# A change to a kernel

A Trainium2 kernel in raw Bass. Each change is traced through the code before it is run; then its result is given, and at the end why.

## The inputs

The reference program's inputs, by name, type and shape:

~~~text
x: float32 [6250, 128]
src: int32 [106250]
dst: int32 [106250]
edge_attr_16: float32 [106250, 16]
edge_attr_3: float32 [106250, 3]
edge_weight: float32 [106250]
edge_weight1: float32 [106250, 1]
L0_gnn_Wq: float32 [128, 128]
L0_gnn_bq: float32 [128]
L0_gnn_Wk: float32 [128, 128]
L0_gnn_bk: float32 [128]
L0_gnn_Wv: float32 [128, 128]
L0_gnn_bv: float32 [128]
L0_gnn_We1: float32 [128, 1]
L0_gnn_be1: float32 [128]
L0_gnn_We2: float32 [8, 128]
L0_gnn_be2: float32 [8]
L0_gnn_Wo: float32 [128, 128]
L0_gnn_bo: float32 [128]
L0_gnn_ln_g: float32 [128]
L0_gnn_ln_b: float32 [128]
L1_gnn_W_l: float32 [128, 128]
L1_gnn_b_l: float32 [128]
L1_gnn_W_r: float32 [128, 128]
L1_gnn_b_r: float32 [128]
L1_gnn_att: float32 [4, 32]
L1_gnn_bias: float32 [128]
L2_gnn_W: float32 [128, 128]
L2_gnn_att_src: float32 [128]
L2_gnn_att_dst: float32 [128]
L2_gnn_bias: float32 [128]
L2_gnn_gamma: float32 [128]
L2_gnn_beta: float32 [128]
L3_gnn_Wr0: float32 [128, 128]
L3_gnn_br0: float32 [128]
L3_gnn_Ws0: float32 [128, 128]
L3_gnn_Wr1: float32 [128, 128]
L3_gnn_br1: float32 [128]
L3_gnn_Ws1: float32 [128, 128]
~~~

## The kernel

This version passes the check below. Parts that the changes do not touch are left out, as marked.

~~~python
from contextlib import ExitStack, contextmanager
import concourse.bass as bass
from concourse import mybir
P = 128
N = 6250
E = 106250
D = 128
NB = 50
NP = NB * P
G = 7
R = 126
W = G * P
T = R * G
EP = T * P
SLOTS = 3
CB = 5
NC = NB // CB
assert EP >= E + N and NP >= N + P and R % SLOTS == 0 and R % 2 == 0 and NC * CB == NB and NC % 2 == 0
H0, H1 = 8, 4
HB = 50
# ... lines 21 to 30 left out
class Stage:
    def __init__(self, nc, name, stack):
        self.nc, self.name, self.stack, self.sems = nc, name, stack, []
    def sem(self, name):
        s = self.nc.alloc_semaphore(f"{self.name}_{name}")
        self.sems.append(s)
        return s
    def sb(self, name, shape, dt=F32):
        return self.stack.enter_context(self.nc.sbuf_tensor(f"{self.name}_{name}", shape, dt))
# ... lines 40 to 44 left out
        st = Stage(nc, name, stack)
# ... lines 46 to 48 left out
class Chain:
    def __init__(self, eng, sem):
        self.eng, self.sem, self.n = eng, sem, 0
    def __call__(self, ins):
# ... lines 53 to 58 stand in the diff
def per_tile(ap, g=G):
    return ap.rearrange("p (o n) -> p o n", o=1).to_broadcast([ap.shape[0], g, ap.shape[1]])
def group(col, gi, width=1):
    return col[:, bass.ds(gi * (G * width), G * width)]
# ... lines 63 to 67 left out
        sb = lambda n, s, dt=F32: keep.enter_context(nc.sbuf_tensor(f"{name}_{n}", s, dt))
        self.other = sb("other", [P, T], I32)
# ... lines 70 to 77 left out
def constants(nc, keep):
# ... lines 79 to 81 left out
    sb = lambda n, s, dt=F32: keep.enter_context(nc.sbuf_tensor(f"const_{n}", s, dt))
    c.ident, c.ident_bf = sb("ident", [P, P]), sb("ident_bf", [P, P], BF16)
    c.lane, c.column = sb("lane", [P, 1]), sb("column", [P, P])
    c.before, c.after = sb("before", [P, P]), sb("after", [P, P])
    c.ones = sb("ones", [P, P])
    with stage(nc, "constants") as st:
        made, ones_ready, ident_ready, bf_ready = (st.sem(n) for n in ("made", "ones", "ident", "bf"))
        with nc.Block() as block:
# ... lines 90 to 107 left out
            def _(dve):
                dve.wait_ge(ident_ready, 2)
# ... lines 110 to 124 stand in the diff
        ps_counts, ps_sums = st.ps("counts", [P, 512]), st.ps("sums", [P, 512])
        loaded, steps, paid, split = (st.sem(n) for n in ("loaded", "steps", "paid", "split"))
        cleared, hot_ready, hot_used, counted, copied, summed = (
            st.sem(n) for n in ("cleared", "hot_ready", "hot_used", "counted", "copied", "summed"))
        with nc.Block() as block:
            @block.sync
            def _(sp):
                for buf, src in ((key, key_d), (other, other_d), (weight, weight_d), (real, real_d)):
                    sp.dma_start(buf[:], src).then_inc(loaded, 16)
                sp.wait_ge(loaded, 64)
            @block.scalar
            def _(act):
                act.wait_ge(loaded, 64)
# ... lines 138 to 168 stand in the diff
                link(dve.tensor_tensor(upto[:], upto[:], totals[:], ALU.subtract))
                link(dve.tensor_tensor(first[:], upto[:], ps_sums[:, 0:HB], ALU.add))
            @block.tensor
# ... lines 172 to 187 stand in the diff
        same, rank, at = st.sb("same", [P, G, P]), st.sb("rank", [P, 2, G]), st.sb("at", [P, 2, G])
        picked = st.sb("picked", [P, G, HB])
        at_i = st.sb("at_i", [P, 2, G], I32)
        pay_slot = st.sb("pay_slot", [P, 2, G, 4])
        running = st.sb("running", [P, 2, HB])
        ps_lo, ps_key = st.ps("lo", [P, 8, P]), st.ps("key", [P, 8, P])
        ps_run, ps_look = st.ps("run", [P, 512]), st.ps("look", [P, G, 64])
        (spread, keys_read, lo_t_ready, ran, snapped, looked, picked_s, look_read, ranked, placed, staged, slot_free,
         pool_go, at_ready) = (
            st.sem(n) for n in ("spread", "keys_read", "lo_t", "ran", "snapped", "looked", "picked", "look_read",
# ... lines 198 to 217 stand in the diff
                        a = lo_bf[:, col].to_broadcast([P, P])
                        b = hi_bf[:, col].to_broadcast([P, P])
                        pe.matmul(ps_lo[:, j, :], a, c.ident_bf[:], start=True, stop=True)
# ... lines 221 to 227 stand in the diff
                    for j in range(G):
                        k = (s * G + j) % 2
# ... lines 230 to 240 stand in the diff
                    for s in range(2):
                        gi = 2 * i + s
                        act.wait_ge(slot_free, gi + 1)
                        act.copy(pay_slot[:, s].rearrange("p g f -> p (g f)"),
                                 group(pay[:].rearrange("p t f -> p (t f)"), gi, 4)).then_inc(staged, 1)
                        for j in range(G):
                            k = (s * G + j) % 2
                            act.wait_ge(ran, gi * G + (j + 1))
# ... lines 249 to 269 stand in the diff
                    dve.tensor_reduce(at[:, s], picked[:], AX.X, ALU.add).then_inc(picked_s, 1)
                    dve.wait_ge(picked_s, gi + 1)
                    dve.wait_ge(slot_free, gi + 1)
                    dve.tensor_tensor(at_i[:, s], at[:, s], rank[:, s], ALU.add).then_inc(at_ready, 1)
# ... lines 274 to 280 stand in the diff
                    for s in range(2):
                        gi = 2 * i + s
                        pool.wait_ge(staged, gi + 1)
                        pool.wait_ge(at_ready, gi + 1)
                        pool.sem_inc(pool_go, 1)
                        for j in range(G):
                            pool.indirect_dma_start(
                                o.payload, bass.IndirectOffsetOnAxis(ap=at_i[:, s, j:j + 1].bitcast(U32), axis=0),
                                pay_slot[:, s, j, :], None).then_inc(scattered[s], 16)
            @block.sync
            def _(sp):
                sp.sem_inc(slot_free, 2)
                with sp.Fori(0, R // 2) as i:
                    for s in range(2):
                        sp.wait_ge(scattered[s], 16 * G * (i + 1))
                        sp.sem_inc(slot_free, 1)
    with stage(nc, f"rows_{o.name}") as st:
        rows = st.sb("rows", [R, W, 4])
        key, rel = st.sb("key", [R, W]), st.sb("rel", [R, W])
# ... lines 300 to 302 left out
        loaded, steps, based, based2, turned = (st.sem(n) for n in ("loaded", "steps", "based", "based2", "turned"))
# ... lines 304 to 360 left out
        turned, copied = st.sem("turned"), st.sem("copied")
# ... lines 362 to 391 left out
def transpose_weights(nc, c, name, pairs):
    with stage(nc, name) as st:
        ps = st.ps("turn", [P, len(pairs), 512])
        turned, copied = st.sem("turned"), st.sem("copied")
        with nc.Block() as block:
            @block.tensor
            def _(pe):
                for n, (dst, src) in enumerate(pairs):
                    k, m = src.shape
                    pe.transpose(ps[0:m, n, 0:k], src, c.ident[0:k, 0:k]).then_inc(turned, 1)
            @block.vector
            def _(dve):
                for n, (dst, src) in enumerate(pairs):
                    k, m = src.shape
                    dve.wait_ge(turned, n + 1)
                    dve.tensor_copy(dst, ps[0:m, n, 0:k]).then_inc(copied, 1)
                dve.wait_ge(copied, len(pairs))
def node_tables(nc, c, name, x, weight, bias, out_w, tables, dots=None):
    with stage(nc, name) as st:
        xs, xt, y = st.sb("xs", [P, 2, CB, D]), st.sb("xt", [P, 2, CB, D]), st.sb("y", [P, 2, CB, out_w])
        prod, dot = st.sb("prod", [P, CB, D]), st.sb("dot", [P, 2, CB])
        ps_t, ps_y = st.ps("t", [P, 8, P]), st.ps("y", [P, CB, 512])
        xs_ready, turned, xt_ready, multiplied, y_ready, dot_ready, slot_free = (
            st.sem(n) for n in ("xs_ready", "turned", "xt_ready", "multiplied", "y_ready", "dot_ready", "slot_free"))
        stored = [st.sem(f"stored{s}") for s in range(2)]
        n_st = len(tables) + (dots is not None)
# ... lines 418 to 433 stand in the diff
                        pe.wait_ge(xs_ready, n + 1)
                        for q in range(CB):
                            mm = pe.transpose(ps_t[:, q, :], xs[:, s, q, :], c.ident[:])
                        mm.then_inc(turned, 1)
                        pe.wait_ge(xt_ready, n + 1)
                        pe.wait_ge(y_ready, n + 1)
                        for q in range(CB):
                            mm = pe.matmul(ps_y[:, q, 0:out_w], xt[:, s, q, :], weight, start=True, stop=True)
                        mm.then_inc(multiplied, 1)
            @block.vector
            def _(dve):
                dve.sem_inc(y_ready, 1)
# ... lines 446 to 452 stand in the diff
                            dve.tensor_tensor(y[:, s], ps_y[:, :, 0:out_w], per_tile(bias, CB), ALU.add).then_inc(y_ready, 1)
                        if dots is not None:
                            dve.wait_ge(y_ready, n + 2)
                            dve.tensor_tensor(prod[:], y[:, s, :, 0:D], per_tile(dots[0], CB),
                                              ALU.mult).then_inc(dot_ready, 1)
                            dve.wait_ge(dot_ready, 2 * n + 1)
# ... lines 459 to 464 stand in the diff
                        sp.wait_ge(y_ready, n + 2)
                        if dots is not None:
                            sp.wait_ge(dot_ready, 2 * n + 2)
                        for table, c0, w in tables:
                            sp.dma_start(table[bass.ds(n * (CB * P), CB * P), :].rearrange("(q p) d -> p q d", p=P),
                                         y[:, s, :, c0:c0 + w]).then_inc(stored[s], 16)
                        if dots is not None:
                            with nc.allow_non_contiguous_dma(reason="one value per node"):
                                sp.dma_start(dots[1][bass.ds(n * (CB * P), CB * P), :].rearrange("(q p) o -> p (q o)", p=P),
                                             dot[:, s]).then_inc(stored[s], 16)
                    for s in range(2):
                        sp.wait_ge(stored[s], (16 * n_st) * (i + 1))
                        sp.sem_inc(slot_free, 1)
def edge_scores(nc, c, o, name, table, table_w, window, window_w, spill, spill_at, scores, heads, mode, k):
    with stage(nc, name) as st:
# ... lines 480 to 487 left out
        (idx_staged, rel_staged, spread, hot_ready, expanded, consumed, reduced, scored, spill_done, pool_go, multiplied,
         leaked) = (
            st.sem(n) for n in ("idx_staged", "rel_staged", "spread", "hot_ready", "expanded", "consumed", "reduced",
                                "scored", "spill_done", "pool_go", "multiplied", "leaked"))
        gathered, win_loaded, spilled = ([st.sem(f"{n}{s}") for s in range(SLOTS)]
                                         for n in ("gathered", "win_loaded", "spilled"))
        bias_mode = mode == "dot"
        if bias_mode:
            length = st.sb("length", [P, SLOTS, G])
            hidden = st.sb("hidden", [P, G, P])
            ps_len, ps_bias = st.ps("len", [P, 8, P]), st.ps("bias", [P, G, H0])
# ... lines 499 to 511 stand in the diff
                    gi = SLOTS * i + s
                    act.wait_ge(consumed, gi + 1)
                    act.copy(idx[:, s], group(o.other, gi)).then_inc(idx_staged, 1)
                    act.copy(rel[:, s], group(o.rel_bf, gi)).then_inc(rel_staged, 1)
                    if bias_mode:
                        act.copy(length[:, s], group(o.weight, gi)).then_inc(len_staged, 1)
                    _, base = nc.values_load_multi_w_load_instructions(
                        o.base[0:1, bass.ds(gi * 8, 8)], engines=[act.engine], min_val=0, max_val=N,
                        skip_runtime_bounds_check_because="keys are node numbers")
                    with nc.allow_non_contiguous_dma(reason="a row of one value per node"):
                        for j in range(G):
                            act.dma_start(win[:, s, j, :], window[bass.ds(base[j], P), :]).then_inc(win_loaded[s], 16)
                def hidden_layer(i, s):
                    gi = SLOTS * i + s
                    if bias_mode:
                        act.wait_ge(len_spread, gi + 1)
                        act.wait_ge(biased, gi + 1)
                        act.activation(hidden[:], ps_len[:, 0:G, :], ACT.Silu, bias=k["be1"],
# ... lines 530 to 536 stand in the diff
                    for s in range(SLOTS):
                        gi = SLOTS * i + s
                        pool.wait_ge(idx_staged, gi + 1)
                        pool.wait_ge(spill_done, gi + 1)
                        pool.sem_inc(pool_go, 1)
                        for j in range(G):
                            pool.indirect_dma_start(
                                rows[:, s, j, :], None, table,
                                bass.IndirectOffsetOnAxis(ap=idx[:, s, j:j + 1].bitcast(U32), axis=0)
                            ).then_inc(gathered[s], 16)
            @block.sync
            def _(sp):
                sp.sem_inc(spill_done, SLOTS)
# ... lines 550 to 561 left out
            def _(pe):
                def spread_columns(i, s):
# ... lines 564 to 566 left out
                    for j in range(G):
                        mm = pe.matmul(ps_rel[:, j, :], rel[:, s, j:j + 1].to_broadcast([P, P]), c.ident_bf[:],
                                       start=True, stop=True)
                    mm.then_inc(spread, 1)
                    if bias_mode:
                        pe.wait_ge(len_staged, gi + 1)
                        pe.wait_ge(hid_ready, gi + 1)
                        for j in range(G):
                            mm = pe.matmul(ps_len[:, j, :], length[:, s, j:j + 1].to_broadcast([P, P]), c.ident[:],
                                           start=True, stop=True)
                        mm.then_inc(len_spread, 1)
                def expand_windows(i, s):
                    gi = SLOTS * i + s
                    pe.wait_ge(hot_ready, gi + 2)
                    pe.wait_ge(win_loaded[s], (16 * G) * (i + 1))
                    pe.wait_ge(consumed, gi + SLOTS)
                    for j in range(G):
                        mm = pe.matmul(ps_x[:, j, 0:window_w], hot_t[:, s, j, :], win[:, s, j, :], start=True, stop=True)
                    mm.then_inc(expanded, 1)
                    if bias_mode:
                        pe.wait_ge(hid_ready, gi + 2)
                        pe.wait_ge(scored, gi + 1)
                        for j in range(G):
                            mm = pe.matmul(ps_bias[:, j, :], hidden[:, j, :], k["we2t"], start=True, stop=True)
# ... lines 591 to 597 stand in the diff
                    gi = SLOTS * i + s
                    dve.wait_ge(spread, gi + 1)
                    dve.tensor_scalar(hot_t[:, s], ps_rel[:, 0:G, :], c.lane[:, 0:1], None,
                                      ALU.is_equal).then_inc(hot_ready, 1)
                def score(i, s):
# ... lines 603 to 606 left out
                    out = scores[:, bass.ds(gi * (G * heads), G * heads)]
                    if mode == "dot":
                        dve.tensor_tensor(prod[:], ps_x[:, 0:G, :], rows[:, s, :, 0:D], ALU.mult).then_inc(consumed, 1)
                        dve.wait_ge(consumed, gi + (SLOTS + 1))
                        dve.tensor_reduce(red[:], prod[:].rearrange("p g (h d) -> p (g h) d", h=heads),
                                          AX.X, ALU.add).then_inc(reduced, 1)
# ... lines 613 to 617 left out
                    elif mode == "gat2":
                        dve.tensor_tensor(prod[:], ps_x[:, 0:G, :], rows[:, s], ALU.add).then_inc(consumed, 1)
# ... lines 620 to 622 left out
                        dve.tensor_tensor(prod[:], act_m[:], per_tile(k["att"]), ALU.mult).then_inc(multiplied, 1)
                        dve.wait_ge(multiplied, gi + 1)
                        dve.tensor_reduce(out, prod[:].rearrange("p g (h d) -> p (g h) d", h=heads),
                                          AX.X, ALU.add).then_inc(scored, 1)
                    else:
                        dve.tensor_tensor(prod[:], rows[:, s], per_tile(k["att"]), ALU.mult).then_inc(multiplied, 1)
                        dve.wait_ge(multiplied, gi + 1)
                        dve.tensor_reduce(red[:], prod[:], AX.X, ALU.add).then_inc(reduced, 1)
                        dve.wait_ge(reduced, gi + 1)
                        dve.tensor_tensor(act_m[:, 0, 0:G], ps_x[:, 0:G, 0], red[:], ALU.add).then_inc(consumed, 1)
                        dve.wait_ge(consumed, gi + (SLOTS + 1))
                        dve.scalar_tensor_tensor(out, act_m[:, 0, 0:G], 0.2, act_m[:, 0, 0:G],
                                                 ALU.mult, ALU.max).then_inc(scored, 1)
# ... lines 636 to 642 stand in the diff
        rows = st.sb("rows", [P, SLOTS, G, D])
        hot, msg = st.sb("hot", [P, SLOTS, G, P]), st.sb("msg", [P, SLOTS, G, D])
        idx = st.sb("idx", [P, SLOTS, G], I32)
        ps_sum = st.ps("sum", [P, SLOTS, 8, P])
        ready, hot_ready, summed, idx_staged, pool_go = (
            st.sem(n) for n in ("ready", "hot_ready", "summed", "idx_staged", "pool_go"))
        loaded = [st.sem(f"loaded{s}") for s in range(SLOTS)]
        per_slot = 16 * (G if spill is None else 1)
        parts = [acc, st.sb("odd", [P, NP])]
        turns = [(G + 1) // 2, G // 2]
        added = [st.sem("added_even"), st.sem("added_odd")]
        def messages(eng, i, s):
            w = alpha[:, bass.ds((SLOTS * i + s) * (G * heads), G * heads)]
            eng.tensor_tensor(msg[:, s].rearrange("p g (h d) -> p (g h) d", h=heads),
                              rows[:, s].rearrange("p g (h d) -> p (g h) d", h=heads),
                              over_tiles(w, D // heads), ALU.mult).then_inc(ready, 1)
        with nc.Block() as block:
# ... lines 660 to 699 left out
            def _(dve):
                def one_hot(i, s):
                    dve.tensor_tensor(hot[:, s], per_tile(c.column[:]), over_tiles(group(o.rel, SLOTS * i + s), P),
                                      ALU.is_equal).then_inc(hot_ready, 1)
                    if spill is None:
                        dve.wait_ge(loaded[s], per_slot * (i + 1))
                        messages(dve, i, s)
                def add(i, s):
                    gi = SLOTS * i + s
                    _, base = nc.values_load_multi_w_load_instructions(
                        o.base[0:1, bass.ds(gi * 8, 8)], engines=[dve.engine], min_val=0, max_val=N,
                        skip_runtime_bounds_check_because="keys are node numbers")
                    dve.wait_ge(summed, gi + (SLOTS + 1))
                    for j in range(G):
                        at = parts[j % 2][:, bass.ds(base[j], P)]
                        dve.wait_ge(added[j % 2], gi * turns[j % 2] + (j // 2 + 1))
                        dve.tensor_tensor(at, at, ps_sum[:, s, j, :], ALU.add).then_inc(added[j % 2], 1)
                for part, done in zip(parts, added):
# ... lines 718 to 729 stand in the diff
                dve.wait_ge(added[0], R * turns[0] + 2)
            @block.tensor
            def _(pe):
                pe.sem_inc(summed, SLOTS)
                with pe.Fori(0, R // SLOTS) as i:
                    for s in range(SLOTS):
                        gi = SLOTS * i + s
                        pe.wait_ge(hot_ready, gi + 1)
                        pe.wait_ge(ready, gi + (SLOTS + 1))
                        for j in range(G):
                            mm = pe.matmul(ps_sum[:, s, j, :], msg[:, s, j, :], hot[:, s, j, :], start=True, stop=True)
                        mm.then_inc(summed, 1)
def segment_softmax(nc, c, o, name, scores, heads, first):
    with stage(nc, name) as st:
# ... lines 744 to 752 left out
            st.sem(n) for n in ("steps", "turned", "copied", "last_ready", "row_turned", "row_ready", "col_turned",
                                "exp_in", "exp_out", "max_in", "max_t", "max_row", "max_all", "done"))
        n_carry = heads * (2 if first else 4)
        cols = scores[:].rearrange("p (r g h) -> p g h r", g=G, h=heads)
        with nc.Block() as block:
            @block.tensor
            def _(pe):
                for h in range(heads):
                    if h >= 2:
                        pe.wait_ge(copied, h - 1)
                    for t in range(G):
                        mm = pe.transpose(ps_turn[0:R, h % 2, t, :], cols[:, t, h, :], c.ident[:])
                    mm.then_inc(turned, 1)
                if first:
                    for h in range(heads):
                        pe.wait_ge(max_in, 1)
                        mm = pe.transpose(ps_col[0:1, 0:R] if h % 2 else ps_row[0:1, 0:R], col_max[:, h:h + 1],
# ... lines 770 to 825 left out
                    link(dve.tensor_scalar(neg[:], first["real"], BIG, -BIG, ALU.mult, ALU.add))
# ... lines 827 to 876 left out
        steps, turn_ready, sined = st.sem("steps"), st.sem("turn_ready"), st.sem("sined")
# ... lines 878 to 899 left out
def batch_norm_relu(nc, acc, k):
    with stage(nc, "batch_norm") as st:
        sq = st.sb("sq", [P, N])
        m, scale, ss = st.sb("m", [P, 1]), st.sb("scale", [P, 1]), st.sb("ss", [P, 1])
        steps, centred, squared, scaled, out = (st.sem(n) for n in ("steps", "centred", "squared", "scaled", "out"))
        var_ready, rooted = st.sem("var_ready"), st.sem("rooted")
        a = acc[:, 0:N]
        with nc.Block() as block:
# ... lines 908 to 923 left out
            def _(act):
# ... lines 925 to 927 left out
                act.wait_ge(var_ready, 1)
                act.activation(scale[:], m[:], ACT.Sqrt).then_inc(rooted, 1)
# ... lines 930 to 932 left out
def node_update(nc, c, name, acc, x, mode, k):
    with stage(nc, name) as st:
        at, xs, xt = (st.sb(n, [P, 2, CB, D]) for n in ("at", "xs", "xt"))
        h, y, z = st.sb("h", [P, CB, D]), st.sb("y", [P, CB, D]), st.sb("z", [P, 2, CB, D])
        stats, mv = st.sb("stats", [P, CB, 6]), st.sb("mv", [P, CB, 2])
        ve, inverse, rs = st.sb("ve", [P, CB]), st.sb("inverse", [P, CB]), st.sb("rs", [P, CB])
        var_ready, rs_ready, stats_go = st.sem("var_ready"), st.sem("rs_ready"), st.sem("stats_go")
        ps_y, ps_t = st.ps("y", [P, 2, 8, P]), st.ps("t", [P, 2, 8, P])
# ... lines 941 to 946 stand in the diff
        n_norms = {"attend": 2, "plain": 1, "conv": 0, "last": 1}[mode]
        n_steps = {"attend": 5, "plain": 1 + (k.get("b") is not None), "conv": 3, "last": 3}[mode] + n_norms * (2 * CB + 3)
# ... lines 949 to 967 stand in the diff
                    for s in range(2):
                        n = 2 * i + s
                        pe.wait_ge(at_ready, n + 1)
                        if own:
                            pe.wait_ge(xs_ready, n + 1)
                            for q in range(CB):
                                mm = pe.transpose(ps_t[:, s, q, :], xs[:, s, q, :], c.ident[:])
                            mm.then_inc(turned, 1)
                            pe.wait_ge(xt_ready, n + 1)
                        for q in range(CB):
                            out_q = ps_y[:, s, q, :]
                            if mode == "plain":
                                mm = pe.transpose(out_q, at[:, s, q, :], c.ident[:])
                            elif mode == "attend":
                                mm = pe.matmul(out_q, at[:, s, q, :], k["w"], start=True, stop=True)
                            else:
                                pe.matmul(out_q, at[:, s, q, :], k["wr"], start=True, stop=False)
                                mm = pe.matmul(out_q, xt[:, s, q, :], k["ws"], start=False, stop=True)
                        mm.then_inc(multiplied, 1)
            @block.vector
            def _(dve):
                dve.sem_inc(slot_free, 2)
                with dve.Fori(0, NC // 2) as i:
                    for s in range(2):
                        n = 2 * i + s
                        count, norms = [0], [0]
                        def link(*several):
                            for ins in several:
                                count[0] += 1
                                ins.then_inc(steps, 1)
                            dve.wait_ge(steps, n * n_steps + count[0])
                        def layer_norm(dst, src):
# ... lines 1000 to 1005 left out
                            dve.wait_ge(rs_ready, n * n_norms + norms[0])
# ... lines 1007 to 1010 left out
                        dve.wait_ge(multiplied, n + 1)
# ... lines 1012 to 1014 left out
                        if mode == "attend":
                            link(dve.tensor_tensor(y[:], product, xb, ALU.add))
                            layer_norm(h[:], y[:])
                            link(dve.tensor_tensor(y[:], h[:], per_tile(k["g"], CB), ALU.mult))
                            link(dve.tensor_tensor(h[:], y[:], per_tile(k["be"], CB), ALU.add))
                            link(dve.tensor_tensor(y[:], h[:], xb, ALU.add))
                            layer_norm(xb, y[:])
                        elif mode == "plain":
# ... lines 1023 to 1042 stand in the diff
                            sp.wait_ge(z_ready, n + 1)
                            sp.dma_start(store[bass.ds(n * (CB * P), CB * P), :].rearrange("(q p) d -> p q d", p=P),
# ... lines 1045 to 1051 stand in the diff
        dram = lambda n, s: nc.dram_tensor(n, s, F32).ap()
        c = constants(nc, keep)
# ... lines 1054 to 1065 stand in the diff
            we1, be1, be2 = lsb("we1", [P, 1]), lsb("be1", [P, 1]), lsb("be2", [P, H0])
            bo, ln_g, ln_b = lsb("bo", [P, D]), lsb("ln_g", [P, D]), lsb("ln_b", [P, D])
# ... lines 1068 to 1081 left out
            cutoff(nc, by_src, cut)
            edge_scores(nc, c, by_src, "scores0", kv_table, 2 * D, q_table, D, spill, D, scores, H0, "dot",
                        {"we1": we1[:, 0:1], "be1": be1[:, 0:1], "we2t": we2t[:]})
            segment_softmax(nc, c, by_src, "softmax0", scores, H0,
                            {"real": by_src.real[:], "cut": cut[:], "be2": be2})
# ... lines 1087 to 1093 stand in the diff
        h_w, att_src, att_dst = sb("h_w", [P, D]), sb("att_src", [P, D]), sb("att_dst", [P, D])
        bias2, gamma, beta = sb("bias2", [P, 1]), sb("gamma", [P, 1]), sb("beta", [P, 1])
        conv_w, conv_b = sb("conv_w", [P, 4, D]), sb("conv_b", [P, 2, D])
        column = lambda v: v.rearrange("(d o) -> d o", o=1)
# ... lines 1098 to 1136 left out
        rows, real = st.sb("rows", [R, W, 4]), st.sb("real", [R, W])
# ... lines 1138 to 1185 left out
~~~

## The check

Each version is built for the chip and then run in the instruction-level simulator with its race detector on. The run must end, and the outputs must be finite and agree with the reference within bounds. A version can fail by a data race, a semaphore race, a deadlock, NaN or inf, wrong values, a read of memory that it has not written, or a refusal by the build. The simulator fills memory that was never written with NaN and refuses most reads of bytes that still belong to an earlier tile.

## Change 1, to the kernel above

~~~diff
--- before.py
+++ after.py
@@ -53,6 +53,18 @@
         self.n += 1
         ins.then_inc(self.sem, 1)
         self.eng.wait_ge(self.sem, self.n)
+def pipelined(eng, rounds, slots, prepare, finish):
+    def steps(i, more):
+        for s in range(slots):
+            if s + 1 < slots:
+                prepare(i, s + 1)
+            elif more:
+                prepare(i + 1, 0)
+            finish(i, s)
+    prepare(0, 0)
+    with eng.Fori(0, rounds - 1) as i:
+        steps(i, True)
+    steps(rounds - 1, False)
 def over_tiles(ap, inner):
     g = ap.shape[1]
     return ap.rearrange("p (g o) -> p g o", o=1).to_broadcast([ap.shape[0], g, inner])
@@ -110,15 +122,16 @@
                 dve.tensor_copy(c.ident_bf[:], c.ident[:]).then_inc(bf_ready, 1)
                 dve.wait_ge(bf_ready, 1)
     return c
-def sort_edges(nc, c, o, key_d, other_d, weight_d, real_d):
+def sort_edges(nc, c, o, key_d, other_d, weight_d, real_d, counts, counted_before, count_next=None):
     with stage(nc, f"load_{o.name}") as st:
         key, other = st.sb("key", [P, T], I32), st.sb("other", [P, T], I32)
         weight, real = st.sb("weight", [P, T]), st.sb("real", [P, T])
         bits = st.sb("bits", [P, T], I32)
-        key_f, lo, hi = st.sb("key_f", [P, T]), st.sb("lo", [P, T]), st.sb("hi", [P, T])
-        lo_bf, hi_bf = st.sb("lo_bf", [P, T], BF16), st.sb("hi_bf", [P, T], BF16)
+        lo_bf, hi, hi_bf = (st.sb(n, [P, T], BF16) for n in ("lo_bf", "hi", "hi_bf"))
         pay = st.sb("pay", [P, T, 4])
-        counts, totals = st.sb("counts", [P, HB]), st.sb("totals", [P, HB])
+        totals = st.sb("totals", [P, HB])
+        if count_next is not None:
+            next_lo, next_hi = st.sb("next_lo", [P, T], BF16), st.sb("next_hi", [P, T], BF16)
         upto, first = st.sb("upto", [P, HB]), st.sb("first", [P, HB])
         one_lo, one_hi = st.sb("one_lo", [P, 2, G, P], BF16), st.sb("one_hi", [P, 2, G, HB], BF16)
         zero = st.sb("zero", [P, P], BF16)
@@ -138,31 +151,37 @@
                 for f, buf in enumerate((key, other, weight, real)):
                     act.copy(pay[:, :, f], buf[:]).then_inc(paid, 1)
                 act.wait_ge(paid, 4)
-                act.wait_ge(counted, 1)
-                act.copy(counts[:], ps_counts[:, 0:HB]).then_inc(copied, 1)
-                act.wait_ge(copied, 1)
+                if not counted_before:
+                    act.wait_ge(counted, 1)
+                    act.copy(counts[:], ps_counts[:, 0:HB]).then_inc(copied, 1)
+                    act.wait_ge(copied, 1)
             @block.vector
             def _(dve):
                 link = Chain(dve, steps)
                 dve.memset(zero[:], 0.0).then_inc(cleared, 1)
                 dve.wait_ge(loaded, 64)
-                link(dve.tensor_copy(key_f[:], key[:]))
                 link(dve.tensor_single_scalar(bits[:], key[:], P - 1, ALU.bitwise_and))
-                link(dve.tensor_copy(lo[:], bits[:]))
                 link(dve.tensor_copy(lo_bf[:], bits[:]))
                 link(dve.tensor_single_scalar(bits[:], key[:], 7, ALU.arith_shift_right))
                 link(dve.tensor_copy(hi[:], bits[:]))
                 link(dve.tensor_scalar(hi_bf[:], hi[:], float(P), None, ALU.mult))
-                dve.sem_inc(hot_used, 2)
-                with dve.Fori(0, R // 2) as i:
-                    for s in range(2):
-                        gi = 2 * i + s
-                        dve.wait_ge(hot_used, gi + 1)
-                        dve.tensor_tensor(one_lo[:, s], per_tile(c.column[:]), over_tiles(group(lo, gi), P),
-                                          ALU.is_equal).then_inc(hot_ready, 1)
-                        dve.tensor_tensor(one_hi[:, s], per_tile(c.column[:, 0:HB]), over_tiles(group(hi, gi), HB),
-                                          ALU.is_equal).then_inc(hot_ready, 1)
-                dve.wait_ge(hot_ready, 2 * R)
+                dve.wait_ge(paid, 4)
+                if count_next is not None:
+                    link(dve.tensor_single_scalar(bits[:], other[:], P - 1, ALU.bitwise_and))
+                    link(dve.tensor_copy(next_lo[:], bits[:]))
+                    link(dve.tensor_single_scalar(bits[:], other[:], 7, ALU.arith_shift_right))
+                    link(dve.tensor_copy(next_hi[:], bits[:]))
+                if not counted_before:
+                    dve.sem_inc(hot_used, 2)
+                    with dve.Fori(0, R // 2) as i:
+                        for s in range(2):
+                            gi = 2 * i + s
+                            dve.wait_ge(hot_used, gi + 1)
+                            dve.tensor_tensor(one_lo[:, s], per_tile(c.column[:]), over_tiles(group(lo_bf, gi), P),
+                                              ALU.is_equal).then_inc(hot_ready, 1)
+                            dve.tensor_tensor(one_hi[:, s], per_tile(c.column[:, 0:HB]), over_tiles(group(hi, gi), HB),
+                                              ALU.is_equal).then_inc(hot_ready, 1)
+                    dve.wait_ge(hot_ready, 2 * R)
                 dve.wait_ge(summed, 1)
                 link(dve.tensor_copy(totals[:], ps_sums[:, 64:64 + HB]))
                 link(dve.tensor_tensor_scan(upto[:], c.ones[:, 0:HB], totals[:], 0.0, ALU.mult, ALU.add))
@@ -172,16 +191,17 @@
             def _(pe):
                 pe.wait_ge(cleared, 1)
                 pe.matmul(ps_counts[:, 0:HB], zero[:], zero[:, 0:HB], start=True, stop=True, skip_group_check=True)
-                with pe.Fori(0, R // 2) as i:
-                    for s in range(2):
-                        gi = 2 * i + s
-                        pe.wait_ge(hot_ready, 2 * gi + 2)
-                        for j in range(G):
-                            mm = pe.matmul(ps_counts[:, 0:HB], one_lo[:, s, j, :], one_hi[:, s, j, :],
-                                           start=False, stop=True, skip_group_check=True)
-                        mm.then_inc(hot_used, 1)
-                pe.matmul(ps_sums[:, 448:450], zero[:], zero[:, 0:2], start=True, stop=True).then_inc(counted, 1)
-                pe.wait_ge(copied, 1)
+                if not counted_before:
+                    with pe.Fori(0, R // 2) as i:
+                        for s in range(2):
+                            gi = 2 * i + s
+                            pe.wait_ge(hot_ready, 2 * gi + 2)
+                            for j in range(G):
+                                mm = pe.matmul(ps_counts[:, 0:HB], one_lo[:, s, j, :], one_hi[:, s, j, :],
+                                               start=False, stop=True, skip_group_check=True)
+                            mm.then_inc(hot_used, 1)
+                    pe.matmul(ps_sums[:, 448:450], zero[:], zero[:, 0:2], start=True, stop=True).then_inc(counted, 1)
+                    pe.wait_ge(copied, 1)
                 pe.matmul(ps_sums[:, 0:HB], c.after[:], counts[:], start=True, stop=True)
                 pe.matmul(ps_sums[:, 64:64 + HB], c.ones[:], counts[:], start=True, stop=True).then_inc(summed, 1)
         one_lo_t = st.sb("one_lo_t", [P, 2, G, P])
@@ -198,20 +218,14 @@
                                 "ranked", "placed", "staged", "slot_free", "pool_go", "at_ready"))
         hot2_ready = st.sem("hot2_ready")
         scattered = [st.sem(f"scattered{s}") for s in range(2)]
-        def pipelined(eng, prepare, finish):
-            prepare(0, 0)
-            with eng.Fori(0, R // 2 - 1) as i:
-                prepare(2 * i + 1, 1)
-                finish(2 * i, 0)
-                prepare(2 * i + 2, 0)
-                finish(2 * i + 1, 1)
-            prepare(R - 1, 1)
-            finish(R - 2, 0)
-            finish(R - 1, 1)
+        if count_next is not None:
+            next_one_lo, next_one_hi = st.sb("next_one_lo", [P, 2, G, P], BF16), st.sb("next_one_hi", [P, 2, G, HB], BF16)
+            next_ready, next_copied = st.sem("next_ready"), st.sem("next_copied")
         with nc.Block() as block:
             @block.tensor
             def _(pe):
-                def spread_keys(gi, s):
+                def spread_keys(i, s):
+                    gi = 2 * i + s
                     pe.wait_ge(keys_read, gi + 1)
                     for j in range(G):
                         col = bass.ds(gi * G + j, 1)
@@ -221,7 +235,8 @@
                         pe.matmul(ps_key[:, j, :], a, c.ident_bf[:], start=True, stop=False)
                         mm = pe.matmul(ps_key[:, j, :], b, c.ident_bf[:], start=False, stop=True)
                     mm.then_inc(spread, 1)
-                def look_up(gi, s):
+                def look_up(i, s):
+                    gi = 2 * i + s
                     pe.wait_ge(lo_t_ready, gi + 1)
                     pe.wait_ge(hot2_ready, 2 * gi + 2)
                     pe.wait_ge(look_read, gi + 1)
@@ -230,11 +245,18 @@
                         pe.wait_ge(snapped, gi * G + (j + 1))
                         pe.matmul(ps_run[:, 0:HB], one_lo[:, s, j, :], one_hi[:, s, j, :], start=False, stop=True,
                                   skip_group_check=True).then_inc(ran, 1)
+                        if count_next is not None:
+                            if j == 0:
+                                pe.wait_ge(next_ready, 2 * gi + 2)
+                            pe.matmul(ps_counts[:, 0:HB], next_one_lo[:, s, j, :], next_one_hi[:, s, j, :], start=False,
+                                      stop=True, skip_group_check=True)
                         pe.matmul(ps_look[:, j, 0:HB], one_lo_t[:, s, j, :], running[:, k, :],
                                   start=True, stop=True).then_inc(looked, 1)
+                if count_next is not None:
+                    pe.matmul(ps_counts[:, 0:HB], zero[:], zero[:, 0:HB], start=True, stop=True, skip_group_check=True)
                 pe.matmul(ps_run[:, 0:HB], c.ident[:], first[:], start=True, stop=True,
                           skip_group_check=True).then_inc(ran, 1)
-                pipelined(pe, spread_keys, look_up)
+                pipelined(pe, R // 2, 2, spread_keys, look_up)
             @block.scalar
             def _(act):
                 with act.Fori(0, R // 2) as i:
@@ -249,21 +271,28 @@
                             act.copy(running[:, k, :], ps_run[:, 0:HB]).then_inc(snapped, 1)
             @block.vector
             def _(dve):
-                def compare(gi, s):
-                    dve.tensor_tensor(one_lo[:, s], per_tile(c.column[:]), over_tiles(group(lo, gi), P),
+                def compare(i, s):
+                    gi = 2 * i + s
+                    dve.tensor_tensor(one_lo[:, s], per_tile(c.column[:]), over_tiles(group(lo_bf, gi), P),
                                       ALU.is_equal).then_inc(hot2_ready, 1)
                     dve.tensor_tensor(one_hi[:, s], per_tile(c.column[:, 0:HB]), over_tiles(group(hi, gi), HB),
                                       ALU.is_equal).then_inc(hot2_ready, 1)
+                    if count_next is not None:
+                        dve.tensor_tensor(next_one_lo[:, s], per_tile(c.column[:]), over_tiles(group(next_lo, gi), P),
+                                          ALU.is_equal).then_inc(next_ready, 1)
+                        dve.tensor_tensor(next_one_hi[:, s], per_tile(c.column[:, 0:HB]),
+                                          over_tiles(group(next_hi, gi), HB), ALU.is_equal).then_inc(next_ready, 1)
                     dve.wait_ge(spread, gi + 1)
                     dve.tensor_scalar(one_lo_t[:, s], ps_lo[:, 0:G, :], c.lane[:, 0:1], None,
                                       ALU.is_equal).then_inc(lo_t_ready, 1)
                     for j in range(G):
-                        dve.scalar_tensor_tensor(same[:, j, :], ps_key[:, j, :], key_f[:, bass.ds(gi * G + j, 1)],
+                        dve.scalar_tensor_tensor(same[:, j, :], ps_key[:, j, :], pay[:, bass.ds(gi * G + j, 1), 0],
                                                  c.before[:], ALU.is_equal, ALU.mult,
                                                  accum_out=rank[:, s, j:j + 1]).then_inc(ranked, 1)
                     dve.wait_ge(ranked, gi * G + G)
                     dve.sem_inc(keys_read, 1)
-                def place(gi, s):
+                def place(i, s):
+                    gi = 2 * i + s
                     dve.wait_ge(looked, gi * G + G)
                     dve.tensor_tensor(picked[:], one_hi[:, s], ps_look[:, :, 0:HB], ALU.mult).then_inc(look_read, 1)
                     dve.wait_ge(look_read, gi + 2)
@@ -274,7 +303,10 @@
                     dve.wait_ge(at_ready, gi + 1)
                 dve.sem_inc(keys_read, 1)
                 dve.sem_inc(look_read, 1)
-                pipelined(dve, compare, place)
+                pipelined(dve, R // 2, 2, compare, place)
+                if count_next is not None:
+                    dve.tensor_copy(count_next[:], ps_counts[:, 0:HB]).then_inc(next_copied, 1)
+                    dve.wait_ge(next_copied, 1)
             @block.gpsimd
             def _(pool):
                 with pool.Fori(0, R // 2) as i:
@@ -418,16 +450,16 @@
         with nc.Block() as block:
             @block.scalar
             def _(act):
-                act.sem_inc(slot_free, 2)
                 with act.Fori(0, NC // 2) as i:
                     for s in range(2):
                         n = 2 * i + s
-                        act.wait_ge(slot_free, n + 1)
+                        act.wait_ge(multiplied, n + 1)
                         act.copy(xs[:, s], x[:, bass.ds(n * CB, CB), :]).then_inc(xs_ready, 1)
                         act.wait_ge(turned, n + 1)
                         act.copy(xt[:, s], ps_t[:, 0:CB, :]).then_inc(xt_ready, 1)
             @block.tensor
             def _(pe):
+                pe.sem_inc(multiplied, 2)
                 with pe.Fori(0, NC // 2) as i:
                     for s in range(2):
                         n = 2 * i + s
@@ -446,7 +478,8 @@
                 with dve.Fori(0, NC // 2) as i:
                     for s in range(2):
                         n = 2 * i + s
-                        dve.wait_ge(multiplied, n + 1)
+                        dve.wait_ge(multiplied, n + 3)
+                        dve.wait_ge(slot_free, n + 1)
                         if bias is None:
                             dve.tensor_copy(y[:, s], ps_y[:, :, 0:out_w]).then_inc(y_ready, 1)
                         else:
@@ -459,6 +492,7 @@
                             dve.tensor_reduce(dot[:, s], prod[:], AX.X, ALU.add).then_inc(dot_ready, 1)
             @block.sync
             def _(sp):
+                sp.sem_inc(slot_free, 2)
                 with sp.Fori(0, NC // 2) as i:
                     for s in range(2):
                         n = 2 * i + s
@@ -499,13 +533,6 @@
             len_staged, len_spread, hid_ready, biased = (
                 st.sem(n) for n in ("len_staged", "len_spread", "hid_ready", "biased"))
         with nc.Block() as block:
-            def staggered(eng, prepare, finish):
-                with eng.Fori(0, R // SLOTS) as i:
-                    prepare(i, 0)
-                    for s in range(1, SLOTS):
-                        prepare(i, s)
-                        finish(i, s - 1)
-                    finish(i, SLOTS - 1)
             @block.scalar
             def _(act):
                 def columns_and_windows(i, s):
@@ -530,7 +557,7 @@
                                        scale=k["we1"]).then_inc(hid_ready, 1)
                 if bias_mode:
                     act.sem_inc(hid_ready, 1)
-                staggered(act, columns_and_windows, hidden_layer)
+                pipelined(act, R // SLOTS, SLOTS, columns_and_windows, hidden_layer)
             @block.gpsimd
             def _(pool):
                 with pool.Fori(0, R // SLOTS) as i:
@@ -591,7 +618,7 @@
                         mm.then_inc(biased, 1)
                 if bias_mode:
                     pe.sem_inc(biased, 1)
-                staggered(pe, spread_columns, expand_windows)
+                pipelined(pe, R // SLOTS, SLOTS, spread_columns, expand_windows)
             @block.vector
             def _(dve):
                 def one_hot(i, s):
@@ -636,7 +663,7 @@
                 dve.sem_inc(consumed, SLOTS)
                 dve.sem_inc(hot_ready, 1)
                 dve.sem_inc(scored, 1)
-                staggered(dve, one_hot, score)
+                pipelined(dve, R // SLOTS, SLOTS, one_hot, score)
                 dve.wait_ge(scored, R + 1)
 def weighted_sum(nc, c, o, name, acc, alpha, heads, spill=None, table=None):
     with stage(nc, name) as st:
@@ -718,12 +745,7 @@
                     dve.memset(part[:], 0.0).then_inc(done, 1)
                 if spill is None:
                     dve.sem_inc(ready, SLOTS)
-                with dve.Fori(0, R // SLOTS) as i:
-                    one_hot(i, 0)
-                    for s in range(1, SLOTS):
-                        one_hot(i, s)
-                        add(i, s - 1)
-                    add(i, SLOTS - 1)
+                pipelined(dve, R // SLOTS, SLOTS, one_hot, add)
                 for done, n in zip(added, turns):
                     dve.wait_ge(done, R * n + 1)
                 dve.tensor_tensor(acc[:], acc[:], parts[1][:], ALU.add).then_inc(added[0], 1)
@@ -941,6 +963,7 @@
         at_ready, xs_ready, turned, xt_ready, multiplied, steps, slot_free, z_ready = (
             st.sem(n) for n in ("at_ready", "xs_ready", "turned", "xt_ready", "multiplied", "steps", "slot_free",
                                 "z_ready"))
+        z_free = st.sem("z_free")
         stored = [st.sem(f"stored{s}") for s in range(2)]
         own = mode in ("conv", "last")
         store = {"conv": k.get("table"), "last": k.get("out")}.get(mode)
@@ -949,19 +972,21 @@
         with nc.Block() as block:
             @block.scalar
             def _(act):
-                with act.Fori(0, NC // 2) as i:
-                    for s in range(2):
-                        n = 2 * i + s
-                        act.wait_ge(slot_free, n + 1)
-                        act.copy(at[:, s].rearrange("p q d -> p (q d)"),
-                                 acc[:, bass.ds(n * (CB * P), CB * P)]).then_inc(at_ready, 1)
-                        if own:
-                            act.copy(xs[:, s], k["own"][:, bass.ds(n * CB, CB), :]).then_inc(xs_ready, 1)
-                            act.wait_ge(turned, n + 1)
-                            act.copy(xt[:, s], ps_t[:, s, 0:CB, :]).then_inc(xt_ready, 1)
-                        for l in range(n_norms):
-                            act.wait_ge(var_ready, n * n_norms + (l + 1))
-                            act.activation(rs[:], inverse[:], ACT.Sqrt).then_inc(rs_ready, 1)
+                def operands(i, s):
+                    n = 2 * i + s
+                    act.wait_ge(slot_free, n + 1)
+                    act.copy(at[:, s].rearrange("p q d -> p (q d)"),
+                             acc[:, bass.ds(n * (CB * P), CB * P)]).then_inc(at_ready, 1)
+                    if own:
+                        act.copy(xs[:, s], k["own"][:, bass.ds(n * CB, CB), :]).then_inc(xs_ready, 1)
+                        act.wait_ge(turned, n + 1)
+                        act.copy(xt[:, s], ps_t[:, s, 0:CB, :]).then_inc(xt_ready, 1)
+                def roots(i, s):
+                    n = 2 * i + s
+                    for l in range(n_norms):
+                        act.wait_ge(var_ready, n * n_norms + (l + 1))
+                        act.activation(rs[:], inverse[:], ACT.Sqrt).then_inc(rs_ready, 1)
+                pipelined(act, NC // 2, 2, operands, roots)
             @block.tensor
             def _(pe):
                 with pe.Fori(0, NC // 2) as i:
@@ -1023,20 +1048,22 @@
                             link(dve.tensor_tensor(y[:], product, xb, ALU.add))
                             layer_norm(xb, y[:])
                         elif mode == "conv":
+                            dve.wait_ge(z_free, n + 1)
                             link(dve.tensor_scalar(k["nodes"][:, bass.ds(n * CB, CB), :], product, 0.0, None, ALU.max))
                             link(dve.tensor_scalar(z[:, s], product, 0.0, None, ALU.max))
                             dve.sem_inc(z_ready, 1)
                         else:
+                            dve.wait_ge(z_free, n + 1)
                             link(dve.tensor_scalar(y[:], product, 0.0, None, ALU.max))
                             link(dve.tensor_tensor(h[:], y[:], xb, ALU.add))
                             layer_norm(z[:, s], h[:])
                             dve.sem_inc(z_ready, 1)
                         assert count[0] == n_steps, (mode, count[0], n_steps)
-                        if store is None:
-                            dve.sem_inc(slot_free, 1)
+                        dve.sem_inc(slot_free, 1)
             if store is not None:
                 @block.sync
                 def _(sp):
+                    sp.sem_inc(z_free, 2)
                     with sp.Fori(0, NC // 2) as i:
                         for s in range(2):
                             n = 2 * i + s
@@ -1045,7 +1072,7 @@
                                          z[:, s]).then_inc(stored[s], 16)
                         for s in range(2):
                             sp.wait_ge(stored[s], 16 * (i + 1))
-                            sp.sem_inc(slot_free, 1)
+                            sp.sem_inc(z_free, 1)
 def gnn_kernel(nc, out, x_in, src, dst, length, edge_weight, real, p):
     with ExitStack() as keep:
         sb = lambda n, s, dt=F32: keep.enter_context(nc.sbuf_tensor(n, s, dt))
@@ -1054,12 +1081,13 @@
         by_src, by_dst = Order(nc, "src", keep), Order(nc, "dst", keep)
         x, acc = sb("x_nodes", [P, NB, D]), sb("acc", [P, NP])
         scores = sb("scores", [P, T * H0])
+        src_counts, dst_counts = sb("src_counts", [P, HB]), sb("dst_counts", [P, HB])
         spill = dram("spill", [R * P, G * D])
         by_dst.real = None
         with ExitStack() as first_layer:
             lsb = lambda n, s, dt=F32: first_layer.enter_context(nc.sbuf_tensor(n, s, dt))
             by_src.real, by_src.length = lsb("real_row", [R, W]), lsb("length_row", [R, W])
-            sort_edges(nc, c, by_src, src, dst, length, real)
+            sort_edges(nc, c, by_src, src, dst, length, real, src_counts, False, dst_counts)
             w_raw = lsb("w_raw", [P, 4, D])
             we2_raw, we2t = lsb("we2_raw", [H0, D]), lsb("we2t", [D, H0])
             qkv_w, qkv_b, wo_t = lsb("qkv_w", [P, 3 * D]), lsb("qkv_b", [P, 3 * D]), lsb("wo_t", [P, D])
@@ -1087,7 +1115,7 @@
             weighted_sum(nc, c, by_src, "sum0", acc, scores, H0, spill=spill)
             node_update(nc, c, "update0", acc, x, "attend",
                         {"w": wo_t[:], "b": bo[:], "g": ln_g[:], "be": ln_b[:]})
-        sort_edges(nc, c, by_dst, dst, src, edge_weight, real)
+        sort_edges(nc, c, by_dst, dst, src, edge_weight, real, dst_counts, True)
         scores1 = scores[:, 0:T * H1]
         lr_w, lr_b = sb("lr_w", [P, 2 * D]), sb("lr_b", [P, 2 * D])
         att, bias1 = sb("att", [P, D]), sb("bias1", [P, D])
~~~

### Trace

1. The diff in order.
 - New `pipelined(eng, rounds, slots, prepare, finish)`.
 - `sort_edges`, first block: `key_f` and `lo` go; `hi` becomes BF16; counting is skipped when `counted_before`; `next_lo`/`next_hi` are made from `other`.
 - `sort_edges`, second block: `next_one_lo/hi`, `next_ready`, `next_copied`; matmuls into `ps_counts`; the rank scalar is read from `pay`; `count_next` is written.
 - `node_tables`: `act` waits on `multiplied` (seeded 2); `dve` waits `n + 3` and `slot_free`; `sp` seeds `slot_free`.
 - `edge_scores`, `weighted_sum`: `pipelined` replaces the staggered loops.
 - `node_update`: `act` is pipelined; `z_free` guards `z`; `slot_free` is always raised by `dve`.
 - `gnn_kernel`: `src_counts`, `dst_counts`.

2. `pipelined`, with slots=3: p0, then in the loop p1,f0,p2,f1,p3,f2 and so on; the last call is `steps(rounds - 1, False)`: p(3r-2),f(3r-3),p(3r-1),f(3r-2),f(3r-1). Every index occurs once. For sort, rounds 63 and slots 2 give p0 | p1,f0,p2,f1 ... | p125,f124,f125, the removed helper's order.

3. Precision of the BF16 buffers: `lo_bf` holds 0..127, `hi` at most 49, `hi_bf` at most 49·128; all are exact with 8 significant bits. `hi` is written before `hi_bf` reads it through `link`, which waits after each instruction. `bits` is reused only after the chain has waited on its reader.

4. Who writes `pay[:, ..., 0]` before `scalar_tensor_tensor` reads it? `act.copy(pay[:, :, f], buf[:])` with f=0 being `key`; `dve.wait_ge(paid, 4)` plus the block boundary order it. The operand is [P,1] fp32, and a key is exact there. It stays legal as a pointer scalar.

5. `counts` in the first sort: `act` copies `ps_counts` to `src_counts` and raises `copied`; PE waits for it. In the second sort PE reads `dst_counts` with no wait inside the block. Its writer is `dve.tensor_copy(count_next[:], ps_counts...)` in the earlier stage, closed by `dve.wait_ge(next_copied, 1)` before that block ends. The branch that drops the wait on `copied` also drops its producer, and no one waits for `hot_used` or `counted` there, so nothing is stranded. `dst` is `other` in the first call and `key` in the second, over the same T columns, so the histogram is the same.

6. The new accumulation: `ps_counts` is [P,512] fp32, a full 2 KiB bank. PE issues the zero matmul with start=True, then 882 matmuls with start=False. Can start=True on `ps_look`, `ps_lo` or `ps_key` clear its bits? The Trainium skill (PSUM page) confines the clear to the output's own bank and quadrants. The tensors take 1+1+2+2+1+1 = 8 banks, so `ps_counts` has its own. No ScalarE or VectorE access touches that bank in the loop; the read comes after the last `place`.

7. Is the last count finished before that read? `place` for gi=125 waits `looked >= 882`; the count matmul for j=6 precedes the `looked` matmul in PE order, and the Trainium skill (TensorE page) says matmuls complete in program order. Closed.

8. `next_one_*` slots: compare(2) overwrites slot 0 after place(0), which waited `looked >= 7`; all seven count matmuls of gi=0 came before. Readiness: PE waits `next_ready >= 2*gi+2` (2, 4, ..., 252); DVE raises two per gi before its wait on `spread`, so no cycle forms.

9. Space in the first sort, bytes per partition: three fp32 [P,882] out (10584), `hi` bf16 in (1764), `next_*` 3528, one-hots 3584+1400, local counts -200, kept counts +400: net -108. Later stages other than the second sort gain 400; their total cannot be formed from the printed lines.

10. `node_tables`: the seed is 2, and matmul n makes it n+3. `act` at n waits n+1: n=0,1 pass; n=2 needs 3, matmul 0 done, so `xs` and `xt` of slot 0 are free. `ps_t`: transpose n comes after PE's own wait on `xt_ready >= n`, so its reader is done. DVE waits n+3, right for its own batch. `y[:, s]` and `dot[:, s]`: at n=2 `slot_free >= 3` needs `stored[0]`; at n=9, 10 needs round 3's second store. `ps_y` keeps its `y_ready` wait. No hole.

11. `edge_scores` across the boundary: p3 now precedes f2.
 - `act` p(g) waits `consumed >= g+1`, score(g-3) done: p3 needs 4, score 0. `idx`, `rel`, `length` and `win` of slot 0 are then consumed.
 - PE spread(3) waits `hid_ready >= 4`, hidden(2), which needs `biased >= 3`, expand(1). PE order is spread2, expand1, spread3, so expand(1) comes earlier.
 - DVE one_hot(3) overwrites `hot_t` slot 0 after score 0.
 - expand(2) needs `hot_ready >= 4` (one_hot 2) and `scored >= 3` (score 1), both before one_hot(3). No cycle.
 - `win_loaded[0]` rises again only after score(0), which follows PE's wait. The tail uses integer gi 123..125.
 - Lines 550-561 and 564-566 are left out.

12. `weighted_sum`: one_hot(g) now follows add(g-2). PE overwrites `ps_sum` slot g%3 after `hot_ready >= g+1`; is add(g-3) complete? add(g-2) waits `added[j % 2]` at (g-2)·turns+1, which counts the memset and every add through g-3. So yes. `hot` and, when DVE makes them, `msg` of slot 0 are free since add(g-3) waited on `summed`. For g=3: add0 waited `summed >= 4`. Slots occupy two banks each, so PE and DVE use different banks. Lines 660-699 are left out.

13. `node_update`: op0 | op1,roots0,op2,roots1. op2 waits `slot_free >= 3`, DVE batch 0 done, which needs all of roots0, already issued. `at`, `xs`, `xt` and `ps_y` of slot 0 were read before DVE passed `multiplied`. For `own`, op(n+1) waits `turned >= n+2`; PE reaches it after matmul n, whose `xt_ready` came from op(n). `z[:, s]` waits `z_free >= n+1`: n=2 needs 3, raised after `stored[0] >= 16`. `act` reads rows n+1 of `own`, which DVE does not write in either mode that has `own`.

14. Weighing: the riskiest new access is `ps_sum` being rewritten while one_hot runs ahead, closed by `dve.wait_ge(added[j % 2], ...)` in the intervening add; next is the bank shared over the second sort loop, closed by the `looked` wait. Left over are unseen waits and registers for tail copies of `values_load`. The forecast is that the version passes.

Verdict before the run: it passes the check (chance of passing: 82 in 100).

### Result

The version passed the check.

## Why change 1 passed

A near version deadlocked:

~~~text
DeadlockException: Deadlock detected!
simulate(): machine quiescent with 6 timeline(s) still parked — deadlock:
  Core 0: SP waits for DVE, DVE waits for ACT, ACT waits for SP.
  The program has branches, so an instruction said to be still to come may never run.
  Core 0: SP is stuck at I-12487 (FusedRegOps, just before kernel.py:1068): conv1_z_ready (Sem110) is 1 and must be >= 2. DVE I-11697 (EventSemaphore, just before kernel.py:1037) adds 1 on each pass of its loop, and DVE is stuck in that loop at I-11746; 1 more instruction would add to it.
[cut]
~~~

From that version to this one:

~~~diff
--- before.py
+++ after.py
@@ -964,4 +964,5 @@
             st.sem(n) for n in ("at_ready", "xs_ready", "turned", "xt_ready", "multiplied", "steps", "slot_free",
                                 "z_ready"))
+        z_free = st.sem("z_free")
         stored = [st.sem(f"stored{s}") for s in range(2)]
         own = mode in ("conv", "last")
@@ -1048,8 +1049,10 @@
                             layer_norm(xb, y[:])
                         elif mode == "conv":
+                            dve.wait_ge(z_free, n + 1)
                             link(dve.tensor_scalar(k["nodes"][:, bass.ds(n * CB, CB), :], product, 0.0, None, ALU.max))
                             link(dve.tensor_scalar(z[:, s], product, 0.0, None, ALU.max))
                             dve.sem_inc(z_ready, 1)
                         else:
+                            dve.wait_ge(z_free, n + 1)
                             link(dve.tensor_scalar(y[:], product, 0.0, None, ALU.max))
                             link(dve.tensor_tensor(h[:], y[:], xb, ALU.add))
@@ -1057,9 +1060,9 @@
                             dve.sem_inc(z_ready, 1)
                         assert count[0] == n_steps, (mode, count[0], n_steps)
-                        if store is None:
-                            dve.sem_inc(slot_free, 1)
+                        dve.sem_inc(slot_free, 1)
             if store is not None:
                 @block.sync
                 def _(sp):
+                    sp.sem_inc(z_free, 2)
                     with sp.Fori(0, NC // 2) as i:
                         for s in range(2):
@@ -1070,5 +1073,5 @@
                         for s in range(2):
                             sp.wait_ge(stored[s], 16 * (i + 1))
-                            sp.sem_inc(slot_free, 1)
+                            sp.sem_inc(z_free, 1)
 def gnn_kernel(nc, out, x_in, src, dst, length, edge_weight, real, p):
     with ExitStack() as keep:
~~~

The change could most easily have broken in `node_update`. `pipelined(act, NC // 2, 2, operands, roots)` makes ScalarE issue op0, op1, roots0, op2, roots1. op2 waits `slot_free >= 3`, so whatever raises `slot_free` to 3 must not need roots1.

Here `dve.sem_inc(slot_free, 1)` runs at the end of each batch. Batch 0 needs only roots0, which was issued before op2. `z` has its own guard: `dve.wait_ge(z_free, n + 1)`, seeded 2 and raised after the stores.

In the near version, with a store, `sp` raised `slot_free`, and only after issuing both stores of a round. The second store waits `z_ready >= 2`, so batch 1, whose layer norm waits on `rs_ready` from roots1. ScalarE issues roots1 after op2, and op2 waits for `sp`.

The message shows this ring: "SP waits for DVE, DVE waits for ACT, ACT waits for SP", with `conv1_z_ready` at 1 and needing 2. The message does not print the mode. It is likely "last", since "conv" has no norms.

The kernel before the change also had `sp` raise `slot_free`, but `act` issued roots1 before op2. The rule, from the code: a wait placed ahead of an instruction on an in-order engine must not depend on that instruction.

On a chip. No chip run of this version is shown, and a pass in the simulator leaves that open.

The trace in hindsight. One clause of step 13 is false: `ps_y` is not read before DVE passes `multiplied`; PE raises `multiplied` when it has written `ps_y`, and DVE reads that product afterwards. The slot is still safe, because `dve.sem_inc(slot_free, 1)` comes only after the batch's `link` waits, so after that read. The rest of step 13 decided it: it runs op0, op1, roots0, op2, roots1, finds `slot_free >= 3` met by DVE batch 0 after roots0, and gives `z` its own wait. The near version's deadlock is the opposite case. Step 14 ranks `ps_sum` as riskiest and leaves this place out, though step 13 had closed it. Steps 11 and 12 rested partly on left-out lines, and step 9 could form no total for later stages. The pass settles, for the simulator and build, the doubts about unseen waits, the space total and the registers of the tail copies of `values_load`.

To carry over. When an engine's loop is pipelined so that the next batch's operand wait comes before the current batch's last work, follow who raises that wait, and check that the raiser needs nothing the engine has yet to issue; a slot credit tied to paired output stores can close a ring.
